# A change to a kernel

A Trainium2 kernel in Tile for eight cores. Each change is traced through the code before it is run; then its result is given, and at the end why.

## The kernel

This version passes the check below.

~~~python
from concourse import bass, mybir
from concourse.libnrt import PhysicalAddress, logical_to_physical_core_id, get_dma_mask_from_physical
from concourse.masks import make_identity
BF = mybir.dt.bfloat16
F32 = mybir.dt.float32
OP = mybir.AluOpType
ACT = mybir.ActivationFunctionType
AX = mybir.AxisListType
LN_EPS = 1e-5
NS = 2
def input_shard_spec():
    s8 = ("core_a", "core_b", "hbm")
    return {
        "x": (s8, None, None),
        "adj": (s8, None, None),
        "nodemask": (s8, None),
    }
def kernel(tc, ins, outs):
    nc = tc.nc
    x_d, adj_d, mask_d = ins["x"], ins["adj"], ins["nodemask"]
    W1_d, b1_d, gam_d, bet_d = ins["L0_gnn_W1"], ins["L0_gnn_b1"], ins["L0_gnn_gamma"], ins["L0_gnn_beta"]
    W2_d, b2_d = ins["L0_gnn_W2"], ins["L0_gnn_b2"]
    Wqk_d, Wv_d = ins["L1_gnn_Wqk"], ins["L1_gnn_Wv"]
    out_d = outs[0]
    with (
        tc.sbuf_pool(name="const", bufs=1) as cp,
        tc.sbuf_pool(name="work", bufs=2) as wp,
        tc.psum_pool(name="ps", bufs=6) as pp,
        tc.psum_pool(name="pst", bufs=2) as pt,
    ):
        nc.scalar.preload_act_table_set("natural_log_exp_and_others")
        adj_t, x_t, w_t, m_t, mB_t = [], [], [], [], []
        for n in range(NS):
            a = cp.tile([128, 4, 512], BF, name=f"adj{n}")
            adj_t.append(a)
            x_t.append(cp.tile([128, 4, 256], BF, name=f"x{n}"))
            w_t.append(cp.tile([128, 4], BF, name=f"w{n}"))
            m_t.append(cp.tile([128, 4], BF, name=f"m{n}"))
            mB_t.append(cp.tile([128, 512], BF, name=f"mB{n}"))
        W1n = cp.tile([128, 4, 256], BF, name="W1n")
        W2n = cp.tile([128, 2, 512], BF, name="W2n")
        Wqkn = cp.tile([128, 2, 512], BF, name="Wqkn")
        Wvn = cp.tile([128, 2, 256], BF, name="Wvn")
        b1c = cp.tile([128, 4], BF, name="b1c")
        gamB = cp.tile([128, 512], BF, name="gamB")
        betB = cp.tile([128, 512], BF, name="betB")
        b2B = cp.tile([128, 256], BF, name="b2B")
        def rows(ap):
            return ap.rearrange("(p t) d -> p t d", t=4)
        def load_adj(n):
            src = rows(adj_d[n])
            for t in range(4):
                eng = nc.sync if t % 2 == 0 else nc.scalar
                eng.dma_start(out=adj_t[n][:, t, :], in_=src[:, t, :])
        load_adj(0)
        nc.gpsimd.dma_start(out=w_t[0][:], in_=adj_d[0, 0, :].rearrange("(p k) -> p k", k=4))
        nc.sync.dma_start(out=x_t[0][:], in_=rows(x_d[0]))
        nc.scalar.dma_start(out=W1n[:], in_=rows(W1_d[:, :]))
        nc.sync.dma_start(out=W2n[:], in_=W2_d[:, :].rearrange("(o p) h -> p o h", p=128))
        nc.gpsimd.dma_start(out=b1c[:], in_=b1_d[:].rearrange("(p t) -> p t", t=4))
        nc.sync.dma_start(out=gamB[:], in_=gam_d[:].partition_broadcast(128))
        nc.sync.dma_start(out=betB[:], in_=bet_d[:].partition_broadcast(128))
        nc.sync.dma_start(out=b2B[:], in_=b2_d[:].partition_broadcast(128))
        nc.sync.dma_start(out=Wqkn[:], in_=Wqk_d[:, :].rearrange("(o p) a -> p o a", p=128))
        nc.sync.dma_start(out=Wvn[:], in_=Wv_d[:, :].rearrange("(o p) a -> p o a", p=128))
        for n in range(NS):
            nc.gpsimd.dma_start(out=m_t[n][:], in_=mask_d[n].rearrange("(p t) -> p t", t=4))
            nc.gpsimd.dma_start(out=mB_t[n][:], in_=mask_d[n].partition_broadcast(128))
        load_adj(1)
        nc.sync.dma_start(out=x_t[1][:], in_=rows(x_d[1]))
        nc.gpsimd.dma_start(out=w_t[1][:], in_=adj_d[1, 0, :].rearrange("(p k) -> p k", k=4))
        identf = cp.tile([128, 128], F32, name="identf")
        make_identity(nc, identf[:])
        ident = cp.tile([128, 128], BF, name="ident")
        nc.vector.tensor_copy(ident[:], identf[:])
        onesb = cp.tile([128, 128], BF, name="onesb")
        nc.vector.memset(onesb[:], 1.0)
        onesf = cp.tile([128, 128], F32, name="onesf")
        nc.vector.memset(onesf[:], 1.0)
        epsc = cp.tile([128, 1], F32, name="epsc")
        nc.vector.memset(epsc[:], LN_EPS)
        W1T = cp.tile([128, 2, 512], BF, name="W1T")
        W2cT = cp.tile([128, 4, 256], BF, name="W2cT")
        Mm = cp.tile([128, 2, 256], BF, name="Mm")
        tB = cp.tile([128, 256], F32, name="tB")
        b1f = cp.tile([128, 4], F32, name="b1f")
        def transposes(dst_ps, pairs):
            for col, src in pairs:
                nc.tensor.transpose(dst_ps[:, col:col + 128], src, ident[:])
        def prep_w1():
            nc.vector.tensor_copy(b1f[:], b1c[:])
            ps = pt.tile([128, 1024], BF, name="tr")
            transposes(ps, [(kd * 512 + t * 128, W1n[:, t, kd * 128:(kd + 1) * 128]) for kd in range(2) for t in range(4)])
            nc.scalar.copy(W1T[:].rearrange("p a b -> p (a b)"), ps[:])
        def prep_w2():
            W2g = cp.tile([128, 2, 512], F32, name="W2g")
            W2c = cp.tile([128, 2, 512], BF, name="W2c")
            junk = cp.tile([128, 512], BF, name="junk")
            sm = cp.tile([128, 8], F32, name="w2sm")
            for o in range(2):
                nc.vector.scalar_tensor_tensor(W2g[:, o, :], W2n[:, o, :], 1.0, gamB[:], OP.mult, OP.mult, accum_out=sm[:, o:o + 1])
                nc.vector.scalar_tensor_tensor(junk[:], W2n[:, o, :], 1.0, betB[:], OP.mult, OP.mult, accum_out=sm[:, 2 + o:3 + o])
            nc.vector.tensor_scalar_mul(sm[:, 4:6], sm[:, 0:2], 1.0 / 512)
            for o in range(2):
                nc.vector.tensor_scalar(W2c[:, o, :], W2g[:, o, :], sm[:, 4 + o:5 + o], None, OP.subtract)
            ps = pt.tile([128, 1024], BF, name="tr")
            W2cv = W2c[:].rearrange("p o (q t) -> p o t q", t=4)
            transposes(ps, [(t * 256 + o * 128, W2cv[:, o, t, :]) for t in range(4) for o in range(2)])
            nc.scalar.copy(W2cT[:].rearrange("p a b -> p (a b)"), ps[:])
            dg = cp.tile([128, 2, 128], F32, name="tdg")
            tps = pp.tile([128, 512], F32, name="mm")
            for o in range(2):
                nc.vector.tensor_scalar_mul(dg[:, o, :], identf[:], sm[:, 2 + o:3 + o])
                nc.tensor.matmul(tps[:, o * 128:(o + 1) * 128], lhsT=onesf[:], rhs=dg[:, o, :], start=True, stop=True)
            nc.vector.tensor_copy(tB[:], tps[:, 0:256])
        def prep_m():
            WT = cp.tile([128, 4, 256], BF, name="WT")
            ps = pt.tile([128, 1024], BF, name="tr")
            transposes(ps, [(ab * 256 + o * 128, Wqkn[:, o, ab * 128:(ab + 1) * 128]) for ab in range(4) for o in range(2)])
            nc.scalar.copy(WT[:].rearrange("p a b -> p (a b)"), ps[:])
            mp = pp.tile([128, 512], F32, name="mm")
            for o in range(2):
                for a in range(2):
                    nc.tensor.matmul(mp[:, o * 256:(o + 1) * 256], lhsT=WT[:, a, o * 128:(o + 1) * 128], rhs=WT[:, 2 + a, :], start=(a == 0), stop=(a == 1))
            nc.scalar.copy(Mm[:].rearrange("p a b -> p (a b)"), mp[:])
        def rstd_of(dst, var):
            nc.scalar.activation(dst, var, ACT.Ln, bias=epsc[:])
            nc.scalar.activation(dst, dst, ACT.Exp, scale=-0.5)
        outb = []
        def sample(n):
            adj, x, w, m, mB = adj_t[n], x_t[n], w_t[n], m_t[n], mB_t[n]
            H = wp.tile([128, 4, 512], BF, name="H")
            for t in range(4):
                nc.vector.tensor_scalar(H[:, t, :], adj[:, t, :], 0.0, None, OP.not_equal)
            adjm = wp.tile([128, 4, 512], BF, name="adjm")
            for t in range(4):
                nc.gpsimd.tensor_tensor(adjm[:, t, :], adj[:, t, :], mB[:], OP.mult)
            x2b = wp.tile([128, 4, 256], BF, name="x2b")
            HT = wp.tile([128, 4, 512], BF, name="HT")
            HTB = wp.tile([128, 4, 512], BF, name="HTB")
            Be = wp.tile([128, 4], F32, name="Be")
            Hv = H[:].rearrange("p t (q k) -> p t k q", k=4)
            for kk in range(2):
                ps = pt.tile([128, 1024], BF, name="tr")
                transposes(ps, [(k2 * 512 + t * 128, Hv[:, t, kk * 2 + k2, :]) for k2 in range(2) for t in range(4)])
                for k2 in range(2):
                    k = kk * 2 + k2
                    nc.scalar.activation(HT[:, k, :], ps[:, k2 * 512:(k2 + 1) * 512], ACT.Copy, accum_out=Be[:, k:k + 1])
            Ber = wp.tile([128, 4], F32, name="Ber")
            nc.vector.tensor_scalar_max(Ber[:], Be[:], 1.0)
            nc.vector.reciprocal(Ber[:], Ber[:])
            for k in range(4):
                nc.vector.tensor_scalar_mul(HTB[:, k, :], HT[:, k, :], Ber[:, k:k + 1])
            dps = pp.tile([128, 512], F32, name="mm")
            for t in range(4):
                for k in range(4):
                    nc.tensor.matmul(dps[:, t:t + 1], lhsT=HT[:, k, t * 128:(t + 1) * 128], rhs=w[:, k:k + 1], start=(k == 0), stop=(k == 3))
            D = wp.tile([128, 4], F32, name="D")
            Dm = wp.tile([128, 4], F32, name="Dm")
            nc.vector.tensor_scalar(Dm[:], dps[:, 0:4], 0.0, None, OP.is_gt)
            nc.vector.tensor_scalar_max(D[:], dps[:, 0:4], 1e-30)
            nc.vector.reciprocal(D[:], D[:])
            nc.vector.tensor_tensor(D[:], D[:], Dm[:], OP.mult)
            Dg = wp.tile([128, 4, 128], BF, name="Dg")
            for t in range(4):
                nc.vector.tensor_scalar_mul(Dg[:, t, :], ident[:], D[:, t:t + 1])
            dbp = pp.tile([128, 512], F32, name="mm")
            for t in range(4):
                nc.tensor.matmul(dbp[:, t * 128:(t + 1) * 128], lhsT=onesb[:], rhs=Dg[:, t, :], start=True, stop=True)
            DB = wp.tile([128, 512], F32, name="DB")
            nc.scalar.copy(DB[:], dbp[:])
            A = wp.tile([128, 4, 512], BF, name="A")
            for i in range(4):
                aps = pp.tile([128, 512], F32, name="mm")
                for k in range(4):
                    nc.tensor.matmul(aps[:, 0:512 - 128 * i], lhsT=HTB[:, k, i * 128:(i + 1) * 128], rhs=HT[:, k, i * 128:512], start=(k == 0), stop=(k == 3))
                if i % 2 == 0:
                    nc.vector.tensor_copy(A[:, i, i * 128:512], aps[:, 0:512 - 128 * i])
                else:
                    nc.scalar.copy(A[:, i, i * 128:512], aps[:, 0:512 - 128 * i])
            for i in range(1, 4):
                ps = pt.tile([128, 1024], BF, name="tr")
                transposes(ps, [(j * 128, A[:, j, i * 128:(i + 1) * 128]) for j in range(i)])
                nc.vector.tensor_copy(A[:, i, 0:i * 128], ps[:, 0:i * 128])
            zT = wp.tile([128, 2, 512], BF, name="zT")
            for o in range(2):
                zps = pp.tile([128, 512], F32, name="mm")
                for c in range(4):
                    nc.tensor.matmul(zps[:], lhsT=x[:, c, o * 128:(o + 1) * 128], rhs=A[:, c, :], start=(c == 0), stop=(c == 3))
                nc.vector.tensor_tensor(zT[:, o, :], zps[:], DB[:], OP.mult)
            hT = wp.tile([128, 4, 512], BF, name="hT")
            hq = wp.tile([128, 4, 512], BF, name="hq")
            for t in range(4):
                hps = pp.tile([128, 512], F32, name="mm")
                for o in range(2):
                    nc.tensor.matmul(hps[:], lhsT=W1T[:, o, t * 128:(t + 1) * 128], rhs=zT[:, o, :], start=(o == 0), stop=(o == 1))
                nc.scalar.activation(hT[:, t, :], hps[:], ACT.Relu, bias=b1f[:, t:t + 1])
                nc.gpsimd.tensor_tensor(hq[:, t, :], hT[:, t, :], hT[:, t, :], OP.mult)
            for t in range(4):
                nc.vector.scalar_tensor_tensor(x2b[:, t, :], x[:, t, :], 2.0, b2B[:], OP.mult, OP.add)
            sps = pp.tile([128, 512], F32, name="mm")
            for ct in range(4):
                for t in range(4):
                    nc.tensor.matmul(sps[:, ct:ct + 1], lhsT=hT[:, t, ct * 128:(ct + 1) * 128], rhs=onesb[:, 0:1], start=(t == 0), stop=(t == 3))
                for t in range(4):
                    nc.tensor.matmul(sps[:, 4 + ct:5 + ct], lhsT=hq[:, t, ct * 128:(ct + 1) * 128], rhs=onesb[:, 0:1], start=(t == 0), stop=(t == 3))
            st = wp.tile([128, 8], F32, name="st")
            nc.vector.tensor_scalar_mul(st[:], sps[:, 0:8], 1.0 / 512)
            var = wp.tile([128, 4], F32, name="var")
            nc.vector.tensor_tensor(var[:], st[:, 0:4], st[:, 0:4], OP.mult)
            nc.vector.tensor_tensor(var[:], st[:, 4:8], var[:], OP.subtract)
            nc.vector.tensor_scalar_max(var[:], var[:], 0.0)
            rs = wp.tile([128, 4], F32, name="rs")
            rstd_of(rs[:], var[:])
            xw = wp.tile([128, 4, 256], BF, name="xw")
            for ct in range(4):
                wps = pp.tile([128, 512], F32, name="mm")
                for t in range(4):
                    nc.tensor.matmul(wps[:, 0:256], lhsT=hT[:, t, ct * 128:(ct + 1) * 128], rhs=W2cT[:, t, :], start=(t == 0), stop=(t == 3))
                nc.vector.scalar_tensor_tensor(xw[:, ct, :], wps[:, 0:256], rs[:, ct:ct + 1], tB[:], OP.mult, OP.add)
            r = wp.tile([128, 4, 256], F32, name="r")
            bst = wp.tile([128, 4, 6], F32, name="bst")
            mv = wp.tile([128, 4, 2], F32, name="mv")
            for ct in range(4):
                yps = pp.tile([128, 512], F32, name="mm")
                for c in range(4):
                    nc.tensor.matmul(yps[:, 0:256], lhsT=A[:, c, ct * 128:(ct + 1) * 128], rhs=xw[:, c, :], start=(c == 0), stop=(c == 3))
                nc.vector.scalar_tensor_tensor(r[:, ct, :], yps[:, 0:256], D[:, ct:ct + 1], x2b[:, ct, :], OP.mult, OP.add)
                nc.vector.bn_stats(bst[:, ct, :], r[:, ct, :])
                nc.vector.bn_aggr(mv[:, ct, :], bst[:, ct, :])
            rs1 = wp.tile([128, 4], F32, name="rs1")
            rstd_of(rs1[:], mv[:, :, 1])
            x1 = wp.tile([128, 4, 256], BF, name="x1")
            for ct in range(4):
                nc.vector.tensor_scalar(x1[:, ct, :], r[:, ct, :], mv[:, ct, 0:1], rs1[:, ct:ct + 1], OP.subtract, OP.mult)
            x1T = wp.tile([128, 2, 512], BF, name="x1T")
            ps = pt.tile([128, 1024], BF, name="tr")
            transposes(ps, [(o * 512 + t * 128, x1[:, t, o * 128:(o + 1) * 128]) for t in range(4) for o in range(2)])
            nc.scalar.copy(x1T[:, 0, :], ps[:, 0:512])
            nc.vector.tensor_copy(x1T[:, 1, :], ps[:, 512:1024])
            y2T = wp.tile([128, 2, 512], BF, name="y2T")
            for o in range(2):
                yps = pp.tile([128, 512], F32, name="mm")
                for q in range(2):
                    nc.tensor.matmul(yps[:], lhsT=Mm[:, q, o * 128:(o + 1) * 128], rhs=x1T[:, q, :], start=(q == 0), stop=(q == 1))
                nc.scalar.copy(y2T[:, o, :], yps[:])
            wv = wp.tile([128, 4], F32, name="wv")
            junk2 = wp.tile([128, 512], BF, name="junk2")
            for t in range(4):
                sp = pp.tile([128, 512], F32, name="mm")
                for o in range(2):
                    nc.tensor.matmul(sp[:], lhsT=y2T[:, o, t * 128:(t + 1) * 128], rhs=x1T[:, o, :], start=(o == 0), stop=(o == 1))
                nc.vector.scalar_tensor_tensor(
                    junk2[:].rearrange("p (a b) -> p a b", a=4), sp[:].rearrange("p (a b) -> p a b", a=4), 1.0 / 16.0,
                    adjm[:, t, :].rearrange("p (q k) -> p k q", k=4), OP.mult, OP.mult, accum_out=wv[:, t:t + 1])
            nc.vector.tensor_tensor(wv[:], wv[:], m[:], OP.mult)
            v = []
            for h in range(2):
                vp = pp.tile([128, 512], F32, name="mm")
                for t2 in range(2):
                    t = h * 2 + t2
                    for o in range(2):
                        nc.tensor.matmul(vp[:, t2 * 256:(t2 + 1) * 256], lhsT=x1T[:, o, t * 128:(t + 1) * 128], rhs=Wvn[:, o, :], start=(o == 0), stop=(o == 1))
                v.append(vp)
            sm = wp.tile([128, 16], F32, name="sm")
            nc.vector.reduce_max(sm[:, 0:1], wv[:], AX.X)
            mps = pt.tile([128, 512], F32, name="tr")
            nc.tensor.transpose(mps[0:1, 0:128], sm[:, 0:1], identf[:])
            nc.vector.reduce_max(sm[0:1, 1:2], mps[0:1, 0:128], AX.X)
            mps2 = pt.tile([128, 512], F32, name="tr")
            nc.tensor.matmul(mps2[:, 0:1], lhsT=onesf[0:1, :], rhs=sm[0:1, 1:2], start=True, stop=True)
            nc.vector.tensor_scalar_mul(sm[:, 2:3], mps2[:, 0:1], -1.0)
            e = wp.tile([128, 4], F32, name="e")
            nc.scalar.activation(e[:], wv[:], ACT.Exp, bias=sm[:, 2:3], accum_out=sm[:, 3:4])
            mps3 = pt.tile([128, 512], F32, name="tr")
            nc.tensor.matmul(mps3[:, 0:1], lhsT=onesf[:], rhs=sm[:, 3:4], start=True, stop=True)
            nc.vector.reciprocal(sm[:, 4:5], mps3[:, 0:1])
            nc.vector.tensor_scalar_mul(e[:], e[:], sm[:, 4:5])
            r2 = wp.tile([128, 4, 256], F32, name="r2")
            bst2 = wp.tile([128, 4, 6], F32, name="bst2")
            mv2 = wp.tile([128, 4, 2], F32, name="mv2")
            for t in range(4):
                nc.vector.scalar_tensor_tensor(r2[:, t, :], v[t // 2][:, (t % 2) * 256:(t % 2 + 1) * 256], e[:, t:t + 1], x1[:, t, :], OP.mult, OP.add)
                nc.vector.bn_stats(bst2[:, t, :], r2[:, t, :])
                nc.vector.bn_aggr(mv2[:, t, :], bst2[:, t, :])
            rs2 = wp.tile([128, 4], F32, name="rs2")
            rstd_of(rs2[:], mv2[:, :, 1])
            ob = cp.tile([128, 4, 256], BF, name=f"ob{n}")
            for t in range(4):
                nc.vector.tensor_scalar(ob[:, t, :], r2[:, t, :], mv2[:, t, 0:1], rs2[:, t:t + 1], OP.subtract, OP.mult)
            outb.append(ob)
        recv = [cp.tile([128, 8, 1024], BF, name=f"recv{n}") for n in range(NS)]
        def arms(fn):
            for arm in tc.SwitchCoreId([mybir.EngineType.Pool, mybir.EngineType.SP]):
                rank = arm.logical % 8
                base = arm.logical - rank
                node = arm.node_id_4
                ph = [logical_to_physical_core_id(base + q, node, trn_type="TRN2") for q in range(8)]
                fn(arm, rank, ph, node)
        prep_w1()
        prep_w2()
        prep_m()
        sample(0)
        sample(1)
        with tc.collective(replica_groups=[list(range(8))], shared_outs=[r[:] for r in recv], sems=NS) as cc:
            for n in range(NS):
                def body(arm, rank, ph, node, n=n):
                    if rank == 0:
                        tot = sum(bin(get_dma_mask_from_physical(ph[q], ph[0])).count("1") for q in range(1, 8))
                        if n == 0:
                            cc.wait_entry_barrier(synchronizes=[recv[0][:], recv[1][:]])
                        ov = out_d[:, :, :].rearrange("(r s) (p t) d -> s p r (t d)", s=2, t=4)[n]
                        nc.sync.dma_start(out=ov[:, 0, :], in_=outb[n][:].rearrange("p t d -> p (t d)"))
                        cc.wait_inc(cc.sems[n], tot, acquire=[recv[n][:]])
                        nc.sync.dma_start(out=ov[:, 1:8, :], in_=recv[n][:, 1:8, :])
                    else:
                        pa = PhysicalAddress.from_phys(ph[0], node_id=node)
                        cc.remote_dma(recv[n][:, rank, :], outb[n][:].rearrange("p t d -> p (t d)"), remote_sem=cc.sems[n],
                                      pid=pa.pnc, routing_id=pa.rid, dma_engine_mask=get_dma_mask_from_physical(arm.pa.phys, ph[0]))
                arms(body)
~~~

## The check

Each version is built for the chip and then run in the instruction-level simulator with its race detector on. The run must end, and the outputs must be finite and agree with the reference within bounds. A version can fail by a data race, a semaphore race, a deadlock, NaN or inf, wrong values, a read of memory that it has not written, or a refusal by the build. The simulator fills memory that was never written with NaN and refuses most reads of bytes that still belong to an earlier tile. Tile gives a tile its slot at its first write; tiles of one tag take their slots in the order in which the code first writes them, while other ready work may be reordered; a deadlock over slots is found when the kernel is built.

## Change 1, to the kernel above

~~~diff
--- before.py
+++ after.py
@@ -24,15 +24,26 @@
     out_d = outs[0]
     with (
         tc.sbuf_pool(name="const", bufs=1) as cp,
-        tc.sbuf_pool(name="work", bufs=2) as wp,
+        tc.sbuf_pool(name="work", bufs=1) as wp,
         tc.psum_pool(name="ps", bufs=6) as pp,
-        tc.psum_pool(name="pst", bufs=2) as pt,
+        tc.psum_pool(name="psv", bufs=2) as pv,
     ):
         nc.scalar.preload_act_table_set("natural_log_exp_and_others")
+        warm = cp.tile([128, 512], BF, name="warm")
+        nc.vector.memset(warm[:], 0.0)
+        ident = cp.tile([128, 128], BF, name="ident")
+        make_identity(nc, ident[:])
+        identf = cp.tile([128, 128], F32, name="identf")
+        make_identity(nc, identf[:])
+        onesb = cp.tile([128, 128], BF, name="onesb")
+        nc.vector.memset(onesb[:], 1.0)
+        onesf = cp.tile([128, 128], F32, name="onesf")
+        nc.vector.memset(onesf[:], 1.0)
+        epsc = cp.tile([128, 1], F32, name="epsc")
+        nc.vector.memset(epsc[:], LN_EPS)
         adj_t, x_t, w_t, m_t, mB_t = [], [], [], [], []
         for n in range(NS):
-            a = cp.tile([128, 4, 512], BF, name=f"adj{n}")
-            adj_t.append(a)
+            adj_t.append(cp.tile([128, 4, 512], BF, name=f"adj{n}"))
             x_t.append(cp.tile([128, 4, 256], BF, name=f"x{n}"))
             w_t.append(cp.tile([128, 4], BF, name=f"w{n}"))
             m_t.append(cp.tile([128, 4], BF, name=f"m{n}"))
@@ -49,76 +60,71 @@
             return ap.rearrange("(p t) d -> p t d", t=4)
         def load_adj(n):
             src = rows(adj_d[n])
-            for t in range(4):
-                eng = nc.sync if t % 2 == 0 else nc.scalar
-                eng.dma_start(out=adj_t[n][:, t, :], in_=src[:, t, :])
+            nc.sync.dma_start(out=adj_t[n][:, 0:2, :], in_=src[:, 0:2, :])
+            nc.scalar.dma_start(out=adj_t[n][:, 2:4, :], in_=src[:, 2:4, :])
         load_adj(0)
+        load_adj(1)
         nc.gpsimd.dma_start(out=w_t[0][:], in_=adj_d[0, 0, :].rearrange("(p k) -> p k", k=4))
+        nc.gpsimd.dma_start(out=w_t[1][:], in_=adj_d[1, 0, :].rearrange("(p k) -> p k", k=4))
+        nc.gpsimd.dma_start(out=b1c[:], in_=b1_d[:].rearrange("(p t) -> p t", t=4))
+        nc.sync.dma_start(out=W1n[:], in_=rows(W1_d[:, :]))
         nc.sync.dma_start(out=x_t[0][:], in_=rows(x_d[0]))
-        nc.scalar.dma_start(out=W1n[:], in_=rows(W1_d[:, :]))
+        nc.sync.dma_start(out=x_t[1][:], in_=rows(x_d[1]))
         nc.sync.dma_start(out=W2n[:], in_=W2_d[:, :].rearrange("(o p) h -> p o h", p=128))
-        nc.gpsimd.dma_start(out=b1c[:], in_=b1_d[:].rearrange("(p t) -> p t", t=4))
         nc.sync.dma_start(out=gamB[:], in_=gam_d[:].partition_broadcast(128))
         nc.sync.dma_start(out=betB[:], in_=bet_d[:].partition_broadcast(128))
         nc.sync.dma_start(out=b2B[:], in_=b2_d[:].partition_broadcast(128))
         nc.sync.dma_start(out=Wqkn[:], in_=Wqk_d[:, :].rearrange("(o p) a -> p o a", p=128))
         nc.sync.dma_start(out=Wvn[:], in_=Wv_d[:, :].rearrange("(o p) a -> p o a", p=128))
         for n in range(NS):
-            nc.gpsimd.dma_start(out=m_t[n][:], in_=mask_d[n].rearrange("(p t) -> p t", t=4))
-            nc.gpsimd.dma_start(out=mB_t[n][:], in_=mask_d[n].partition_broadcast(128))
-        load_adj(1)
-        nc.sync.dma_start(out=x_t[1][:], in_=rows(x_d[1]))
-        nc.gpsimd.dma_start(out=w_t[1][:], in_=adj_d[1, 0, :].rearrange("(p k) -> p k", k=4))
-        identf = cp.tile([128, 128], F32, name="identf")
-        make_identity(nc, identf[:])
-        ident = cp.tile([128, 128], BF, name="ident")
-        nc.vector.tensor_copy(ident[:], identf[:])
-        onesb = cp.tile([128, 128], BF, name="onesb")
-        nc.vector.memset(onesb[:], 1.0)
-        onesf = cp.tile([128, 128], F32, name="onesf")
-        nc.vector.memset(onesf[:], 1.0)
-        epsc = cp.tile([128, 1], F32, name="epsc")
-        nc.vector.memset(epsc[:], LN_EPS)
+            nc.sync.dma_start(out=mB_t[n][:], in_=mask_d[n].partition_broadcast(128))
+            nc.sync.dma_start(out=m_t[n][:], in_=mask_d[n].rearrange("(p t) -> p t", t=4))
         W1T = cp.tile([128, 2, 512], BF, name="W1T")
         W2cT = cp.tile([128, 4, 256], BF, name="W2cT")
         Mm = cp.tile([128, 2, 256], BF, name="Mm")
         tB = cp.tile([128, 256], F32, name="tB")
         b1f = cp.tile([128, 4], F32, name="b1f")
+        def pst():
+            return pp.tile([128, 1024], BF, name="tr", tag="mm")
+        def psf():
+            return pp.tile([128, 512], F32, name="mm", tag="mm")
         def transposes(dst_ps, pairs):
             for col, src in pairs:
                 nc.tensor.transpose(dst_ps[:, col:col + 128], src, ident[:])
         def prep_w1():
+            ps = pst()
+            transposes(ps, [(kd * 512 + t * 128, W1n[:, t, kd * 128:(kd + 1) * 128]) for kd in range(2) for t in range(4)])
+            nc.vector.tensor_copy(W1T[:].rearrange("p a b -> p (a b)"), ps[:])
             nc.vector.tensor_copy(b1f[:], b1c[:])
-            ps = pt.tile([128, 1024], BF, name="tr")
-            transposes(ps, [(kd * 512 + t * 128, W1n[:, t, kd * 128:(kd + 1) * 128]) for kd in range(2) for t in range(4)])
-            nc.scalar.copy(W1T[:].rearrange("p a b -> p (a b)"), ps[:])
-        def prep_w2():
-            W2g = cp.tile([128, 2, 512], F32, name="W2g")
-            W2c = cp.tile([128, 2, 512], BF, name="W2c")
-            junk = cp.tile([128, 512], BF, name="junk")
-            sm = cp.tile([128, 8], F32, name="w2sm")
-            for o in range(2):
-                nc.vector.scalar_tensor_tensor(W2g[:, o, :], W2n[:, o, :], 1.0, gamB[:], OP.mult, OP.mult, accum_out=sm[:, o:o + 1])
-                nc.vector.scalar_tensor_tensor(junk[:], W2n[:, o, :], 1.0, betB[:], OP.mult, OP.mult, accum_out=sm[:, 2 + o:3 + o])
-            nc.vector.tensor_scalar_mul(sm[:, 4:6], sm[:, 0:2], 1.0 / 512)
-            for o in range(2):
-                nc.vector.tensor_scalar(W2c[:, o, :], W2g[:, o, :], sm[:, 4 + o:5 + o], None, OP.subtract)
-            ps = pt.tile([128, 1024], BF, name="tr")
+        W2g = cp.tile([128, 2, 512], F32, name="W2g")
+        W2c = cp.tile([128, 2, 512], BF, name="W2c")
+        junk = cp.tile([128, 512], BF, name="junk")
+        w2s = cp.tile([128, 8], F32, name="w2sm")
+        def prep_w2a():
+            for o in range(2):
+                nc.vector.scalar_tensor_tensor(W2g[:, o, :], W2n[:, o, :], 1.0, gamB[:], OP.mult, OP.mult, accum_out=w2s[:, o:o + 1])
+                nc.vector.scalar_tensor_tensor(junk[:], W2n[:, o, :], 1.0, betB[:], OP.mult, OP.mult, accum_out=w2s[:, 2 + o:3 + o])
+            nc.vector.tensor_scalar_mul(w2s[:, 4:6], w2s[:, 0:2], 1.0 / 512)
+            for o in range(2):
+                nc.vector.tensor_scalar(W2c[:, o, :], W2g[:, o, :], w2s[:, 4 + o:5 + o], None, OP.subtract)
+        def prep_w2b():
+            ps = pst()
             W2cv = W2c[:].rearrange("p o (q t) -> p o t q", t=4)
             transposes(ps, [(t * 256 + o * 128, W2cv[:, o, t, :]) for t in range(4) for o in range(2)])
             nc.scalar.copy(W2cT[:].rearrange("p a b -> p (a b)"), ps[:])
             dg = cp.tile([128, 2, 128], F32, name="tdg")
-            tps = pp.tile([128, 512], F32, name="mm")
-            for o in range(2):
-                nc.vector.tensor_scalar_mul(dg[:, o, :], identf[:], sm[:, 2 + o:3 + o])
+            tps = psf()
+            for o in range(2):
+                nc.gpsimd.tensor_scalar(dg[:, o, :], identf[:], w2s[:, 2 + o:3 + o], 1.0, OP.mult, OP.mult)
                 nc.tensor.matmul(tps[:, o * 128:(o + 1) * 128], lhsT=onesf[:], rhs=dg[:, o, :], start=True, stop=True)
-            nc.vector.tensor_copy(tB[:], tps[:, 0:256])
-        def prep_m():
-            WT = cp.tile([128, 4, 256], BF, name="WT")
-            ps = pt.tile([128, 1024], BF, name="tr")
+            nc.scalar.copy(tB[:], tps[:, 0:256])
+        WT = cp.tile([128, 4, 256], BF, name="WT")
+        def prep_ma():
+            ps = pst()
             transposes(ps, [(ab * 256 + o * 128, Wqkn[:, o, ab * 128:(ab + 1) * 128]) for ab in range(4) for o in range(2)])
             nc.scalar.copy(WT[:].rearrange("p a b -> p (a b)"), ps[:])
-            mp = pp.tile([128, 512], F32, name="mm")
+        def prep_mb():
+            mp = psf()
             for o in range(2):
                 for a in range(2):
                     nc.tensor.matmul(mp[:, o * 256:(o + 1) * 256], lhsT=WT[:, a, o * 128:(o + 1) * 128], rhs=WT[:, 2 + a, :], start=(a == 0), stop=(a == 1))
@@ -127,168 +133,195 @@
             nc.scalar.activation(dst, var, ACT.Ln, bias=epsc[:])
             nc.scalar.activation(dst, dst, ACT.Exp, scale=-0.5)
         outb = []
+        for n in range(NS):
+            outb.append(cp.tile([128, 4, 256], BF, name=f"ob{n}"))
+        def norm_tile(dst, src, mv, rs, nb, t):
+            if t % 2 == 0:
+                nc.vector.tensor_scalar(dst, src, mv[:, t, 0:1], rs[:, t:t + 1], OP.subtract, OP.mult)
+            else:
+                nc.scalar.activation(dst, src, ACT.Identity, scale=rs[:, t:t + 1], bias=nb[:, t:t + 1])
         def sample(n):
             adj, x, w, m, mB = adj_t[n], x_t[n], w_t[n], m_t[n], mB_t[n]
-            H = wp.tile([128, 4, 512], BF, name="H")
-            for t in range(4):
-                nc.vector.tensor_scalar(H[:, t, :], adj[:, t, :], 0.0, None, OP.not_equal)
-            adjm = wp.tile([128, 4, 512], BF, name="adjm")
-            for t in range(4):
-                nc.gpsimd.tensor_tensor(adjm[:, t, :], adj[:, t, :], mB[:], OP.mult)
-            x2b = wp.tile([128, 4, 256], BF, name="x2b")
-            HT = wp.tile([128, 4, 512], BF, name="HT")
-            HTB = wp.tile([128, 4, 512], BF, name="HTB")
-            Be = wp.tile([128, 4], F32, name="Be")
+            def T(shape, dt, name):
+                return wp.tile(shape, dt, name=f"{name}_{n}")
+            H = T([128, 4, 512], BF, "H")
+            for t in (0, 2):
+                nc.vector.tensor_scalar(H[:, t:t + 2, :], adj[:, t:t + 2, :], 0.0, None, OP.not_equal)
+            HT = T([128, 4, 512], BF, "HT")
+            HTB = T([128, 4, 512], BF, "HTB")
+            Be = T([128, 4], F32, "Be")
+            Ber = T([128, 4], F32, "Ber")
             Hv = H[:].rearrange("p t (q k) -> p t k q", k=4)
             for kk in range(2):
-                ps = pt.tile([128, 1024], BF, name="tr")
+                ps = pst()
                 transposes(ps, [(k2 * 512 + t * 128, Hv[:, t, kk * 2 + k2, :]) for k2 in range(2) for t in range(4)])
-                for k2 in range(2):
-                    k = kk * 2 + k2
-                    nc.scalar.activation(HT[:, k, :], ps[:, k2 * 512:(k2 + 1) * 512], ACT.Copy, accum_out=Be[:, k:k + 1])
-            Ber = wp.tile([128, 4], F32, name="Ber")
+                k = kk * 2
+                nc.scalar.activation(HT[:, k, :], ps[:, 0:512], ACT.Copy, accum_out=Be[:, k:k + 1])
+                nc.vector.tensor_scalar(HT[:, k + 1, :], ps[:, 512:1024], 1.0, 0.0, OP.mult, OP.add, accum_out=Be[:, k + 1:k + 2])
             nc.vector.tensor_scalar_max(Ber[:], Be[:], 1.0)
             nc.vector.reciprocal(Ber[:], Ber[:])
             for k in range(4):
                 nc.vector.tensor_scalar_mul(HTB[:, k, :], HT[:, k, :], Ber[:, k:k + 1])
-            dps = pp.tile([128, 512], F32, name="mm")
+            yield
+            dps = psf()
             for t in range(4):
                 for k in range(4):
                     nc.tensor.matmul(dps[:, t:t + 1], lhsT=HT[:, k, t * 128:(t + 1) * 128], rhs=w[:, k:k + 1], start=(k == 0), stop=(k == 3))
-            D = wp.tile([128, 4], F32, name="D")
-            Dm = wp.tile([128, 4], F32, name="Dm")
+            D = T([128, 4], F32, "D")
+            Dm = T([128, 4], F32, "Dm")
             nc.vector.tensor_scalar(Dm[:], dps[:, 0:4], 0.0, None, OP.is_gt)
             nc.vector.tensor_scalar_max(D[:], dps[:, 0:4], 1e-30)
             nc.vector.reciprocal(D[:], D[:])
             nc.vector.tensor_tensor(D[:], D[:], Dm[:], OP.mult)
-            Dg = wp.tile([128, 4, 128], BF, name="Dg")
-            for t in range(4):
-                nc.vector.tensor_scalar_mul(Dg[:, t, :], ident[:], D[:, t:t + 1])
-            dbp = pp.tile([128, 512], F32, name="mm")
-            for t in range(4):
-                nc.tensor.matmul(dbp[:, t * 128:(t + 1) * 128], lhsT=onesb[:], rhs=Dg[:, t, :], start=True, stop=True)
-            DB = wp.tile([128, 512], F32, name="DB")
-            nc.scalar.copy(DB[:], dbp[:])
-            A = wp.tile([128, 4, 512], BF, name="A")
+            Dg = T([128, 4, 128], BF, "Dg")
+            for t in range(4):
+                nc.gpsimd.tensor_scalar(Dg[:, t, :], ident[:], D[:, t:t + 1], 1.0, OP.mult, OP.mult)
+            A = T([128, 4, 512], BF, "A")
             for i in range(4):
-                aps = pp.tile([128, 512], F32, name="mm")
+                aps = psf()
                 for k in range(4):
                     nc.tensor.matmul(aps[:, 0:512 - 128 * i], lhsT=HTB[:, k, i * 128:(i + 1) * 128], rhs=HT[:, k, i * 128:512], start=(k == 0), stop=(k == 3))
-                if i % 2 == 0:
-                    nc.vector.tensor_copy(A[:, i, i * 128:512], aps[:, 0:512 - 128 * i])
-                else:
-                    nc.scalar.copy(A[:, i, i * 128:512], aps[:, 0:512 - 128 * i])
+                nc.scalar.copy(A[:, i, i * 128:512], aps[:, 0:512 - 128 * i])
+            yield
+            dbp = psf()
+            for t in range(4):
+                nc.tensor.matmul(dbp[:, t * 128:(t + 1) * 128], lhsT=onesb[:], rhs=Dg[:, t, :], start=True, stop=True)
+            ps = pst()
+            off = [0, 0, 128, 384]
             for i in range(1, 4):
-                ps = pt.tile([128, 1024], BF, name="tr")
-                transposes(ps, [(j * 128, A[:, j, i * 128:(i + 1) * 128]) for j in range(i)])
-                nc.vector.tensor_copy(A[:, i, 0:i * 128], ps[:, 0:i * 128])
-            zT = wp.tile([128, 2, 512], BF, name="zT")
-            for o in range(2):
-                zps = pp.tile([128, 512], F32, name="mm")
+                transposes(ps, [(off[i] + j * 128, A[:, j, i * 128:(i + 1) * 128]) for j in range(i)])
+                nc.vector.tensor_copy(A[:, i, 0:i * 128], ps[:, off[i]:off[i] + i * 128])
+            DB = T([128, 512], F32, "DB")
+            nc.scalar.copy(DB[:], dbp[:])
+            adjm = T([128, 4, 512], BF, "adjm")
+            yield
+            zT = T([128, 2, 512], BF, "zT")
+            for o in range(2):
+                zps = psf()
                 for c in range(4):
                     nc.tensor.matmul(zps[:], lhsT=x[:, c, o * 128:(o + 1) * 128], rhs=A[:, c, :], start=(c == 0), stop=(c == 3))
                 nc.vector.tensor_tensor(zT[:, o, :], zps[:], DB[:], OP.mult)
-            hT = wp.tile([128, 4, 512], BF, name="hT")
-            hq = wp.tile([128, 4, 512], BF, name="hq")
-            for t in range(4):
-                hps = pp.tile([128, 512], F32, name="mm")
+            x2b = T([128, 4, 256], BF, "x2b")
+            nc.gpsimd.tensor_tensor(x2b[:], x[:], x[:], OP.add)
+            nc.gpsimd.tensor_tensor(x2b[:], x2b[:], b2B[:].unsqueeze(1).to_broadcast([128, 4, 256]), OP.add)
+            for t in range(4):
+                nc.gpsimd.tensor_tensor(adjm[:, t, :], adj[:, t, :], mB[:], OP.mult)
+            yield
+            hT = T([128, 4, 512], BF, "hT")
+            hq = T([128, 4, 512], BF, "hq")
+            for t in range(4):
+                hps = psf()
                 for o in range(2):
                     nc.tensor.matmul(hps[:], lhsT=W1T[:, o, t * 128:(t + 1) * 128], rhs=zT[:, o, :], start=(o == 0), stop=(o == 1))
                 nc.scalar.activation(hT[:, t, :], hps[:], ACT.Relu, bias=b1f[:, t:t + 1])
-                nc.gpsimd.tensor_tensor(hq[:, t, :], hT[:, t, :], hT[:, t, :], OP.mult)
-            for t in range(4):
-                nc.vector.scalar_tensor_tensor(x2b[:, t, :], x[:, t, :], 2.0, b2B[:], OP.mult, OP.add)
-            sps = pp.tile([128, 512], F32, name="mm")
+                nc.vector.tensor_tensor(hq[:, t, :], hT[:, t, :], hT[:, t, :], OP.mult)
+            yield
+            wps = []
             for ct in range(4):
+                wps.append(psf())
                 for t in range(4):
-                    nc.tensor.matmul(sps[:, ct:ct + 1], lhsT=hT[:, t, ct * 128:(ct + 1) * 128], rhs=onesb[:, 0:1], start=(t == 0), stop=(t == 3))
-                for t in range(4):
-                    nc.tensor.matmul(sps[:, 4 + ct:5 + ct], lhsT=hq[:, t, ct * 128:(ct + 1) * 128], rhs=onesb[:, 0:1], start=(t == 0), stop=(t == 3))
-            st = wp.tile([128, 8], F32, name="st")
+                    nc.tensor.matmul(wps[ct][:, 0:256], lhsT=hT[:, t, ct * 128:(ct + 1) * 128], rhs=W2cT[:, t, :], start=(t == 0), stop=(t == 3))
+                if ct == 1:
+                    sps = psf()
+                    for c2 in range(4):
+                        for t in range(4):
+                            nc.tensor.matmul(sps[:, c2:c2 + 1], lhsT=hT[:, t, c2 * 128:(c2 + 1) * 128], rhs=onesb[:, 0:1], start=(t == 0), stop=(t == 3))
+                        for t in range(4):
+                            nc.tensor.matmul(sps[:, 4 + c2:5 + c2], lhsT=hq[:, t, c2 * 128:(c2 + 1) * 128], rhs=onesb[:, 0:1], start=(t == 0), stop=(t == 3))
+            st = T([128, 8], F32, "st")
             nc.vector.tensor_scalar_mul(st[:], sps[:, 0:8], 1.0 / 512)
-            var = wp.tile([128, 4], F32, name="var")
+            var = T([128, 4], F32, "var")
             nc.vector.tensor_tensor(var[:], st[:, 0:4], st[:, 0:4], OP.mult)
             nc.vector.tensor_tensor(var[:], st[:, 4:8], var[:], OP.subtract)
             nc.vector.tensor_scalar_max(var[:], var[:], 0.0)
-            rs = wp.tile([128, 4], F32, name="rs")
+            rs = T([128, 4], F32, "rs")
             rstd_of(rs[:], var[:])
-            xw = wp.tile([128, 4, 256], BF, name="xw")
+            xw = T([128, 4, 256], BF, "xw")
             for ct in range(4):
-                wps = pp.tile([128, 512], F32, name="mm")
-                for t in range(4):
-                    nc.tensor.matmul(wps[:, 0:256], lhsT=hT[:, t, ct * 128:(ct + 1) * 128], rhs=W2cT[:, t, :], start=(t == 0), stop=(t == 3))
-                nc.vector.scalar_tensor_tensor(xw[:, ct, :], wps[:, 0:256], rs[:, ct:ct + 1], tB[:], OP.mult, OP.add)
-            r = wp.tile([128, 4, 256], F32, name="r")
-            bst = wp.tile([128, 4, 6], F32, name="bst")
-            mv = wp.tile([128, 4, 2], F32, name="mv")
+                nc.vector.scalar_tensor_tensor(xw[:, ct, :], wps[ct][:, 0:256], rs[:, ct:ct + 1], tB[:], OP.mult, OP.add)
+            yield
+            r = T([128, 4, 256], F32, "r")
+            bst = T([128, 4, 6], F32, "bst")
+            mv = T([128, 4, 2], F32, "mv")
+            rs1 = T([128, 4], F32, "rs1")
+            nb1 = T([128, 4], F32, "nb1")
+            x1 = T([128, 4, 256], BF, "x1")
             for ct in range(4):
-                yps = pp.tile([128, 512], F32, name="mm")
+                yps = psf()
                 for c in range(4):
                     nc.tensor.matmul(yps[:, 0:256], lhsT=A[:, c, ct * 128:(ct + 1) * 128], rhs=xw[:, c, :], start=(c == 0), stop=(c == 3))
                 nc.vector.scalar_tensor_tensor(r[:, ct, :], yps[:, 0:256], D[:, ct:ct + 1], x2b[:, ct, :], OP.mult, OP.add)
                 nc.vector.bn_stats(bst[:, ct, :], r[:, ct, :])
                 nc.vector.bn_aggr(mv[:, ct, :], bst[:, ct, :])
-            rs1 = wp.tile([128, 4], F32, name="rs1")
-            rstd_of(rs1[:], mv[:, :, 1])
-            x1 = wp.tile([128, 4, 256], BF, name="x1")
-            for ct in range(4):
-                nc.vector.tensor_scalar(x1[:, ct, :], r[:, ct, :], mv[:, ct, 0:1], rs1[:, ct:ct + 1], OP.subtract, OP.mult)
-            x1T = wp.tile([128, 2, 512], BF, name="x1T")
-            ps = pt.tile([128, 1024], BF, name="tr")
+                if ct % 2 == 1:
+                    sl = slice(ct - 1, ct + 1)
+                    rstd_of(rs1[:, sl], mv[:, sl, 1])
+                    nc.vector.scalar_tensor_tensor(nb1[:, sl], mv[:, sl, 0], -1.0, rs1[:, sl], OP.mult, OP.mult)
+                    for t in (ct - 1, ct):
+                        norm_tile(x1[:, t, :], r[:, t, :], mv, rs1, nb1, t)
+            yield
+            x1T = T([128, 2, 512], BF, "x1T")
+            ps = pst()
             transposes(ps, [(o * 512 + t * 128, x1[:, t, o * 128:(o + 1) * 128]) for t in range(4) for o in range(2)])
             nc.scalar.copy(x1T[:, 0, :], ps[:, 0:512])
             nc.vector.tensor_copy(x1T[:, 1, :], ps[:, 512:1024])
-            y2T = wp.tile([128, 2, 512], BF, name="y2T")
-            for o in range(2):
-                yps = pp.tile([128, 512], F32, name="mm")
+            yield
+            y2T = T([128, 2, 512], BF, "y2T")
+            for o in range(2):
+                yps = psf()
                 for q in range(2):
                     nc.tensor.matmul(yps[:], lhsT=Mm[:, q, o * 128:(o + 1) * 128], rhs=x1T[:, q, :], start=(q == 0), stop=(q == 1))
                 nc.scalar.copy(y2T[:, o, :], yps[:])
-            wv = wp.tile([128, 4], F32, name="wv")
-            junk2 = wp.tile([128, 512], BF, name="junk2")
-            for t in range(4):
-                sp = pp.tile([128, 512], F32, name="mm")
+            yield
+            wv = T([128, 4], F32, "wv")
+            junk2 = T([128, 512], BF, "junk2")
+            for t in range(4):
+                sp = psf()
                 for o in range(2):
                     nc.tensor.matmul(sp[:], lhsT=y2T[:, o, t * 128:(t + 1) * 128], rhs=x1T[:, o, :], start=(o == 0), stop=(o == 1))
                 nc.vector.scalar_tensor_tensor(
                     junk2[:].rearrange("p (a b) -> p a b", a=4), sp[:].rearrange("p (a b) -> p a b", a=4), 1.0 / 16.0,
                     adjm[:, t, :].rearrange("p (q k) -> p k q", k=4), OP.mult, OP.mult, accum_out=wv[:, t:t + 1])
             nc.vector.tensor_tensor(wv[:], wv[:], m[:], OP.mult)
+            yield
             v = []
             for h in range(2):
-                vp = pp.tile([128, 512], F32, name="mm")
+                vp = pv.tile([128, 512], F32, name="v", tag="v")
                 for t2 in range(2):
                     t = h * 2 + t2
                     for o in range(2):
                         nc.tensor.matmul(vp[:, t2 * 256:(t2 + 1) * 256], lhsT=x1T[:, o, t * 128:(t + 1) * 128], rhs=Wvn[:, o, :], start=(o == 0), stop=(o == 1))
                 v.append(vp)
-            sm = wp.tile([128, 16], F32, name="sm")
+            sm = T([128, 16], F32, "sm")
             nc.vector.reduce_max(sm[:, 0:1], wv[:], AX.X)
-            mps = pt.tile([128, 512], F32, name="tr")
+            mps = psf()
             nc.tensor.transpose(mps[0:1, 0:128], sm[:, 0:1], identf[:])
             nc.vector.reduce_max(sm[0:1, 1:2], mps[0:1, 0:128], AX.X)
-            mps2 = pt.tile([128, 512], F32, name="tr")
+            mps2 = psf()
             nc.tensor.matmul(mps2[:, 0:1], lhsT=onesf[0:1, :], rhs=sm[0:1, 1:2], start=True, stop=True)
             nc.vector.tensor_scalar_mul(sm[:, 2:3], mps2[:, 0:1], -1.0)
-            e = wp.tile([128, 4], F32, name="e")
+            e = T([128, 4], F32, "e")
             nc.scalar.activation(e[:], wv[:], ACT.Exp, bias=sm[:, 2:3], accum_out=sm[:, 3:4])
-            mps3 = pt.tile([128, 512], F32, name="tr")
+            mps3 = psf()
             nc.tensor.matmul(mps3[:, 0:1], lhsT=onesf[:], rhs=sm[:, 3:4], start=True, stop=True)
             nc.vector.reciprocal(sm[:, 4:5], mps3[:, 0:1])
             nc.vector.tensor_scalar_mul(e[:], e[:], sm[:, 4:5])
-            r2 = wp.tile([128, 4, 256], F32, name="r2")
-            bst2 = wp.tile([128, 4, 6], F32, name="bst2")
-            mv2 = wp.tile([128, 4, 2], F32, name="mv2")
+            r2 = T([128, 4, 256], F32, "r2")
+            bst2 = T([128, 4, 6], F32, "bst2")
+            mv2 = T([128, 4, 2], F32, "mv2")
+            rs2 = T([128, 4], F32, "rs2")
+            nb2 = T([128, 4], F32, "nb2")
             for t in range(4):
                 nc.vector.scalar_tensor_tensor(r2[:, t, :], v[t // 2][:, (t % 2) * 256:(t % 2 + 1) * 256], e[:, t:t + 1], x1[:, t, :], OP.mult, OP.add)
                 nc.vector.bn_stats(bst2[:, t, :], r2[:, t, :])
                 nc.vector.bn_aggr(mv2[:, t, :], bst2[:, t, :])
-            rs2 = wp.tile([128, 4], F32, name="rs2")
-            rstd_of(rs2[:], mv2[:, :, 1])
-            ob = cp.tile([128, 4, 256], BF, name=f"ob{n}")
-            for t in range(4):
-                nc.vector.tensor_scalar(ob[:, t, :], r2[:, t, :], mv2[:, t, 0:1], rs2[:, t:t + 1], OP.subtract, OP.mult)
-            outb.append(ob)
+                if t % 2 == 1:
+                    sl = slice(t - 1, t + 1)
+                    rstd_of(rs2[:, sl], mv2[:, sl, 1])
+                    nc.vector.scalar_tensor_tensor(nb2[:, sl], mv2[:, sl, 0], -1.0, rs2[:, sl], OP.mult, OP.mult)
+                    for q in (t - 1, t):
+                        norm_tile(outb[n][:, q, :], r2[:, q, :], mv2, rs2, nb2, q)
+            yield
         recv = [cp.tile([128, 8, 1024], BF, name=f"recv{n}") for n in range(NS)]
         def arms(fn):
             for arm in tc.SwitchCoreId([mybir.EngineType.Pool, mybir.EngineType.SP]):
@@ -297,11 +330,18 @@
                 node = arm.node_id_4
                 ph = [logical_to_physical_core_id(base + q, node, trn_type="TRN2") for q in range(8)]
                 fn(arm, rank, ph, node)
-        prep_w1()
-        prep_w2()
-        prep_m()
-        sample(0)
-        sample(1)
+        E = mybir.EngineType
+        wps_ = psf()
+        for i in range(9):
+            nc.tensor.matmul(wps_[:], lhsT=warm[:, 0:128], rhs=warm[:], start=True, stop=True)
+        prep = {(1, 0): [prep_w1], (0, 2): [prep_w2a], (1, 2): [prep_w2b], (1, 3): [prep_ma], (1, 4): [prep_mb]}
+        with tc.manual_schedule(engines={E.PE, E.Activation, E.DVE, E.Pool}):
+            gens = [sample(0), sample(1)]
+            for step in range(12):
+                for n in range(NS):
+                    next(gens[n], None)
+                    for f in prep.get((n, step), []):
+                        f()
         with tc.collective(replica_groups=[list(range(8))], shared_outs=[r[:] for r in recv], sems=NS) as cc:
             for n in range(NS):
                 def body(arm, rank, ph, node, n=n):
~~~

### Trace

1. The diff, in order.
- Pools: `work` goes to `bufs=1`; `pst` goes; `psv` (2 banks) comes; `ps` keeps 6.
- Constants: `warm` added; `ident` is built directly in BF; the ones and eps tiles move up.
- Loads: `adj` in two halves; `mB_t` and `m_t` move from gpsimd to sync.
- Helpers: `pst()` and `psf()` share tag `mm`.
- Preps: split into `prep_w2a`, `prep_w2b`, `prep_ma`, `prep_mb`; `dg` moves to gpsimd, `tB` and `W1T` copies swap engines.
- `sample` becomes a generator with `_{n}` tile names; `Be`, `Dg`, `x2b`, `hq` and half the normalisations change engine; the lower-triangle transposes share one bank; `wps` holds four banks beside `sps`.
- Driver: nine warm matmuls, then an interleaved `manual_schedule` on PE, Activation, DVE and Pool. The collective is unchanged.

2. Can `bufs=1` make sample 1 overwrite sample 0? `return wp.tile(shape, dt, name=f"{name}_{n}")` gives each sample its own name, and the default tag follows it. Each such name is allocated once, so no work slot is reused.

3. Does it fit? The large const tiles add to 79872 bytes per partition: constants with `warm` 2560, inputs 14336, weights and vectors 9728, prepared weights 6144, prep scratch 10240, `ob` 4096, `recv` 32768. Per sample, eight 4096-byte BF or F32 tiles plus `r2` make 36864, seven 2048-byte tiles 14336, `Dg` and `junk2` 2048: 53248, doubled 106496. The total is 186368 plus small tiles of a few KiB at most, against about 208 KiB usable by the Trainium skill's SBUF page. It is not within 5 KiB.
PSUM: `[128,1024]` BF and `[128,512]` F32 are both 2048 bytes, one bank; 6 + 2 = 8 banks.

4. Can the fixed order deadlock on tag `mm`? It cannot if each tile's last access is coded before the sixth following tile is first written. First trip: `wps_` is first and has no reader after its nine matmuls; sample 0 step 0 takes two `pst()` tiles, each drained at once. Middle trip, step 5: `wps[0]`, `wps[1]`, `sps`, `wps[2]`, `wps[3]` are five live tiles, at most six slots. `sps` is drained by `st[:]`, then all four `wps` by the `xw` loop, before `yield`. Step 2 holds `dbp` and `ps`, both drained before its `yield`. Step 10 takes `mps`, `mps2`, `mps3`, each drained within the step. No `mm` tile lives across a yield, so a preparation placed between samples finds free banks. Tag `v`: two tiles per sample; sample 1's wait on reads by the `r2` loop of sample 0, coded earlier. Every wait points backward in the code.

5. Do the steps run out right? The yields number 11: after `HTB`, `A`, `DB`/`adjm`, `x2b`/`adjm`, `hq`, `xw`, `x1`, `x1T`, `y2T`, `wv`, and the end. `range(12)` runs bodies 0 to 10; `next(gens[n], None)` absorbs the twelfth. Both `outb` tiles are filled.

6. Are prepared weights written before their first read?
- `W1T` and `b1f`: `(1, 0)`, read at step 4.
- `w2s`, `W2c`: `(0, 2)`, read by `prep_w2b` at `(1, 2)`; `W2cT` and `tB` are read at step 5.
- `WT`: `(1, 3)`; `Mm`: `(1, 4)`, read at step 8.
- `adjm` is allocated at step 2, written at step 3, read at step 9. `x2b` is written at step 3, read at step 6.
All precede their reads under the same names.

7. The triangle bank: `off = [0, 0, 128, 384]` gives i=1 columns 0:128, i=2 128:384, i=3 384:768, disjoint and below 1024. Does a transpose for i=2 collide with the DVE copy for i=1 in that bank? Both touch one tile, and Tile orders two engines on one bank of a tensor. The PSUM page says a 2-byte transpose clears the bank's bits, but nothing accumulates there, so data stands. Sources `A[:, j, i*128:(i+1)*128]` with j < i lie in the upper part written by `nc.scalar.copy` at step 1. The destinations fill the rest of `A`, so no byte stays NaN.

8. `HT`: ACT reads `ps[:, 0:512]` and DVE reads `ps[:, 512:1024]`, same bank; the same per-tensor bank ordering separates them. The values: `HT[:, k + 1, :]` = ps·1.0, and `accum_out` is F32 with `OP.add`. Whether the second op is the reduction or the sum follows it, the result is the row sum. Columns `k` and `k + 1` for k = 0, 2 cover all four of `Be`.

9. `sps` groups: each column runs t = 0..3 to its stop before the next `start`. A start clears bits across the bank, but earlier columns are complete and keep their data. `wps` groups are in other banks, so placing `sps` after ct = 1 breaks nothing.

10. New operands. GpSimd cannot touch PSUM: `dg` reads `identf` and `w2s`; `Dg` reads `ident` and `D`; `x2b` reads `x` and `b2B`; all are SBUF. `x + x` equals the old `2.0 * x`, then b2 is added. `b2B[:].unsqueeze(1).to_broadcast([128, 4, 256])` repeats a source with step 0 in a free dimension; partitions still come from dim 0. Whether these two methods exist is not shown by the printed lines. DVE takes one PSUM input in `xw`, `r`, `r2` and the score product.

11. `norm_tile`: odd t uses `Identity` with scale rs and bias nb = (mean·−1)·rs, thus (x − mean)·rs. Are the statistics there? At ct = 1, `sl` = 0:2, with `mv` written for both; at ct = 3, `sl` = 2:4. `Identity` needs no other table: the ScalarE page states that cheap functions, identity included, appear in every set. The final loop's `q` covers (0,1), then (2,3).

12. Sync loads of `mB_t` and `m_t`: HWDGE cannot cast. The mask's dtype is not printed. `x`, `adj` and `gamma` already go by sync into BF tiles, which suggests BF inputs; a differing mask dtype would be a refusal. This remains a small doubt.

13. Warm-up: `warm` is zeroed by memset before its matmuls, `[128,128]` against `[128,512]` into one bank, each with start. Nothing reads it, so finite zeros end there. The collective reads `outb[n]`, written by DVE and ACT; Tile tracks both.

14. Weighing: no certain fault emerged. The doubts are the builder surface (`manual_schedule`, the broadcast view, GpSimd `tensor_scalar`) and the mask dtype, all of which would show as a refusal. The riskiest new access is the five-bank hold in step 5 under a fixed order; the `xw` loop before its `yield` closes it. The forecast is a pass.

Verdict before the run: it passes the check (chance of passing: 82 in 100).

### Result

The version passed the check.

## Why change 1 passed

A near version deadlocked:

~~~text
concourse.bass_interp.DeadlockException: Deadlock detected!
Tile v_856 (needed by I-857, InstMatmult from kernel.py::292) is waiting for a slot of tag 'v' (without tag= or offset=, a tile's tag is its name) of pool 'psv' (bufs=2); all of that tag's slots are held by v_827, v_832.
If the tiles on a line above must be live at the same time, raise bufs= for their tag or give some of them another tag.
Core 0, ins I-858, InstMatmult from kernel.py::292 deadlocked waiting for instruction I-857, InstMatmult from kernel.py::292 to start in instruction I-858
[cut]
~~~

From that version to this one:

~~~diff
--- before.py
+++ after.py
@@ -284,4 +284,5 @@
                     adjm[:, t, :].rearrange("p (q k) -> p k q", k=4), OP.mult, OP.mult, accum_out=wv[:, t:t + 1])
             nc.vector.tensor_tensor(wv[:], wv[:], m[:], OP.mult)
+            yield
             v = []
             for h in range(2):
@@ -292,5 +293,4 @@
                         nc.tensor.matmul(vp[:, t2 * 256:(t2 + 1) * 256], lhsT=x1T[:, o, t * 128:(t + 1) * 128], rhs=Wvn[:, o, :], start=(o == 0), stop=(o == 1))
                 v.append(vp)
-            yield
             sm = T([128, 16], F32, "sm")
             nc.vector.reduce_max(sm[:, 0:1], wv[:], AX.X)
~~~

The easiest place to break was the `psv` pair. `pv.tile([128, 512], F32, name="v", tag="v")` is called twice per sample, and `bufs=2` holds exactly one sample's pair. Both tiles stay live until the `r2` loop reads `v[t // 2]`.

The passing version has `yield` before `v = []` and none until the end of the body. Sample 0 therefore codes its two writes, the softmax matmuls and the `r2` reads before sample 1 codes its first `vp` matmul. Sample 1 waits only on reads already ahead of it.

The near version had `yield` after `v.append(vp)` instead. The driver then ran sample 1's `vp` matmuls between sample 0's writes and its reads. The message shows it: `v_856`, needed by the matmul I-857, waits while `v_827` and `v_832` hold all of tag `v`; these are likely sample 1's first tile and sample 0's pair. Sample 0's release needs `e`, which needs the PE work on `mps`, `mps2` and `mps3`, coded after I-857. That `manual_schedule` keeps PE in this order is inferred from the message.

The rule, from the message: tiles live together must fit the slots of their tag. The `mm` tag also holds: at most five tiles live in step 5's body against six slots, and none crosses a `yield`.

On a chip. No chip run of this version is shown, and a pass in the simulator leaves that open.

The trace in hindsight. The forecast was right. Step 4 decided it: it counted two `v` tiles per sample and noted that sample 1 waits on the `r2` reads of sample 0, "coded earlier". Step 5's count of 11 yields recounts correctly, as do the byte sums of step 3 (79872, 53248, 186368).



Step 14 named the five-bank hold as the riskiest access; the near run points to the `v` pair, which step 4 had closed in one sentence.

The pass settles the doubts of steps 10, 12 and 14 for the build and simulator: the broadcast view, GpSimd `tensor_scalar`, `manual_schedule` and the mask loads on sync were accepted. Step 12 rested on an unprinted mask dtype and guessed from the other loads.

To carry over. When generators are interleaved under a fixed schedule, list each tile that lives across a `yield` and count it once per generator against its tag's `bufs`. Where a pair fills a tag shared by the generators, and neither tile can be released without work coded on the same engine behind another generator's first write of that tag, as in the near version, write and fully read the pair before that first write, here between two yields; or raise `bufs=` for the tag or give some of the tiles another tag.
